# A change to a kernel

A Trainium2 kernel in raw Bass. Each change is traced through the code before it is run; then its result is given, and at the end why.

## The inputs

From the reference program:

~~~python
kernel_name = 'mk_gps_d1_gnn_r8_09e7db'
~~~

The reference program's inputs, by name, type and shape:

~~~text
x: float32 [6250, 512]
src: int32 [100000]
dst: int32 [100000]
L0_gnn_W_src: float32 [512, 512]
L0_gnn_b_src: float32 [512]
L0_gnn_W_dst: float32 [512, 512]
L0_gnn_b_dst: float32 [512]
L0_gnn_W_val: float32 [512, 512]
L0_gnn_b_val: float32 [512]
L0_gnn_attn_l: float32 [8, 64]
L0_gnn_attn_r: float32 [8, 64]
L0_mix_Wq: float32 [512, 512]
L0_mix_Wk: float32 [512, 512]
L0_mix_Wv: float32 [512, 512]
L0_mix_Wo: float32 [512, 512]
L0_mix_omega_q: float32 [64, 64]
L0_mix_omega_k: float32 [64, 64]
L0_ffn_gate_w: float32 [1, 512, 8]
L0_ffn_experts: float32 [8, 512, 512]
~~~

## The kernel

This version passes the check below. Parts that the changes do not touch are left out, as marked.

~~~python
import concourse.bass as bass
from concourse import mybir
from contextlib import ExitStack
FP32 = mybir.dt.float32
INT32 = mybir.dt.int32
BF16 = mybir.dt.bfloat16
ALU = mybir.AluOpType
ACT = mybir.ActivationFunctionType
AX = mybir.AxisListType
N, D = 6250, 512
E = 100000
H, F = 8, 64
P = 125
T = N // P
ET = E // P
KC = D // 128
GT = 2 * P
G = N // GT
C = H // 2
NCH = 16
CL = E // NCH
CT = CL // P
X = 8
CAP = N // X
SLOT = 112
XT = 7
XR = SLOT * XT
# ... lines 28 to 33 stand in the diff
LOGLAG = 2
EARLY = 5
XW = D + 2
F1 = F + 1
DV = H * F1
NX = XT
AHEAD = 5
XA = X * XT
QN = 4
TS = 10
NOBODY = 1.0e6
TC = 8
TP = ET // TC
HALF = T // 2
TB = 4
NB = -(-CT // TB)
EPS_LN = 1e-5
EPS_PHI = 1e-8
FCLAMP = 50.0
FAR = -1.0e30
BITS = 30
SINK = 8
SCALE = F ** -0.5
def block_tiles(k):
    return NCH * (min(TB * k + TB, CT) - TB * k)
def logits_by(k):
    return sum(block_tiles(j) for j in range(k, NB, 2))
class Steps:
    def __init__(self, eng, sem, passed=None):
        self.passed = passed
        self.eng, self.sem, self.base, self.n, self.i, self.per = eng, sem, 0, 0, 0, 0
    def loop(self, i, per):
        if self.per == 0:
            self.base += self.n
        self.n, self.i, self.per = 0, i, per
    def end(self, trips):
        assert self.n == self.per, (self.n, self.per)
        self.base, self.n, self.i, self.per = self.base + trips * self.per, 0, 0, 0
    def done(self, ins, apart=False):
        self.n += 1
        ins.then_inc(self.sem, 1)
# ... lines 75 to 83 left out
        for n, f in stages:
            if n <= c < T + n:
                f(c - n)
    for c in range(LAG):
        step(c)
    if steps:
        steps.n -= per * LAG
    with eng.Fori(LAG, T) as c:
        if steps:
            steps.loop(c, per)
        for n, f in stages:
            f(c - n)
    if steps:
        steps.end(T)
    for c in range(T, T + LAG):
        step(c)
def rev(a):
    return a[:, ::-1]
def gps_layer(nc, x, srcT, dstT, dst, W_src, b_src, W_dst, b_dst, W_val, b_val, attn_l, attn_r,
              Wq, Wk, Wv, Wo, omega_q, omega_k, gate_w, experts, out):
    ctx = ExitStack()
    with ctx:
        def sb(name, shape, dt=FP32):
            return ctx.enter_context(nc.sbuf_tensor(name, shape, dt))
        def sem(name):
            return ctx.enter_context(nc.semaphore(name))
        def dram(name, shape):
            return nc.dram_tensor(name, shape, FP32, kind="Internal").ap()
        el_tab = dram("el_tab", (N, H))
        er_tab = dram("er_tab", (N, H))
        val_tab = dram("val_tab", (N, DV))
        xm_tab = dram("xm_tab", (N, D))
        er_starts = dram("er_starts", (E, H))
        R1 = sb("R1", [128, 26024])
        R2 = sb("R2", [128, 16384])
        xnT_all = R1[:, 0:KC * N].rearrange("p (k n) -> p k n", k=KC)
        scan_d = R1[:, 0:CL]
        scan_x = R1[:, CL:2 * CL]
        scan_m = R1[:, 2 * CL:3 * CL]
        scan_p = R1[:, 3 * CL:4 * CL + 1]
        acc = R1[0:P, 0:T * XW].rearrange("p (t n) -> p t n", t=T)
# ... lines 125 to 134 stand in the diff
        topf, top_hi, top_lo = [rcnt_[0:TP, TC * k:TC * k + TC] for k in (1, 2, 3)]
        p_starts, t_iota = R2[0:TP, 2500:2500 + P + 1], R2[0:TP, 2700:2700 + T]
        past = R2[0:TP, 0:TC * (P + 1)].rearrange("p (c q) -> p c q", c=TC)
        in_p = R2[0:TP, 1010:1010 + TC * P].rearrange("p (c q) -> p c q", c=TC)
        in_t = R2[0:TP, 2050:2050 + TC * T].rearrange("p (c q) -> p c q", c=TC)
        lt_sb = [R2[0:2 * H, 14592 + GT * s_:14592 + GT * s_ + GT] for s_ in range(2)]
        look = R2[0:P, 0:ET * H]
        exp_w = R2[:, 0:X * KC * D].rearrange("p (e k n) -> p e k n", e=X, k=KC)
        s_wsrc = R2[:, 6400:8448].rearrange("p (k n) -> p k n", k=KC)
        s_wdst = R2[:, 8448:10496].rearrange("p (k n) -> p k n", k=KC)
        s_prod = R2[:, 10496:12544].rearrange("p (k n) -> p k n", k=KC)
        s_al = R2[:, 12544:13056]
        s_ar = R2[:, 13056:13568]
        s_bs = R2[:, 13568:14080]
        s_bd = R2[:, 14080:14592]
        src_i = sb("src_i", [P, ET], INT32)
        dst_i = sb("dst_i", [P, ET], INT32)
        negdst = sb("negdst", [P, ET])
        elr_all = negdst[:, :].rearrange("p (a t h) -> p a t h", a=2, h=H)
        ident = sb("ident", [128, 128])
        ones = sb("ones", [128, 128])
        halves = sb("halves", [128, 128])
        before = sb("before", [128, 128])
        omk = sb("omk", [128, 128])
        omq = sb("omq", [128, 128])
        half2 = sb("half2", [128, 2])
        bval = R2[0:P, 15632:16144]
        welr = R2[:, 16144:16208].rearrange("p (k n) -> p k n", k=KC)
        belr = R2[0:P, 16208:16224]
        gw = sb("gw", [128, KC, X])
        eps = sb("eps", [128, 1])
# ... lines 166 to 172 stand in the diff
            _, v_ = nc.values_load_multi_w_load_instructions(pairs[0:1, bass.ds(c, 1), 0:2].rearrange("p a n -> p (a n)"), engines=(eng_type,),
                                                             min_val=0, max_val=ET // 2 - 1)
            return v_
        work = sb("work", [128, 6400])
        def wk(a, n):
            return work[:, a:a + n]
        x_in = [wk(1024 * b, 1024).rearrange("p (j n) -> p j n", j=2) for b in range(NXI)]
        ln_st6 = [wk(6144 + 12 * b, 12).rearrange("p (j n) -> p j n", j=2) for b in range(2)]
        ln_mv = [wk(6168 + 4 * b, 4).rearrange("p (j n) -> p j n", j=2) for b in range(2)]
        ln_std = [wk(6176 + 2 * b, 2) for b in range(2)]
        ln_rstd = [wk(6180 + 2 * b, 2) for b in range(2)]
        st6 = wk(4128, 12).rearrange("p (j n) -> p j n", j=2)
        mv = wk(4140, 4).rearrange("p (j n) -> p j n", j=2)
        xT = [wk(1000 * b, 1000).rearrange("p (k n) -> p k n", k=KC) for b in range(2)]
        ts = wk(2000, 1000)
        ts3 = ts.rearrange("p (k n) -> p k n", k=KC)
        ts2 = wk(3000, 1000)
        ts23 = ts2.rearrange("p (k n) -> p k n", k=KC)
        phi = wk(4000, 1024).rearrange("p (j n) -> p j n", j=2)
        vext = wk(5024, 1032).rearrange("p (j c n) -> p j c n", j=2, c=C)
        nk = wk(6056, 16).rearrange("p (j n) -> p j n", j=2)
        vout = R2[0:P, 14592:14592 + 2 * DV].rearrange("p (j n) -> p j n", j=2)
        vout4 = vout.rearrange("p j (h f) -> p j h f", h=H)
        xm = [wk(1024 * b, 1024).rearrange("p (j n) -> p j n", j=2) for b in range(2)]
        rq = wk(2048, 1000)
        attnT = [wk(3048 + 1000 * b, 1000).rearrange("p (k n) -> p k n", k=KC) for b in range(2)]
        targets = [work[0:P, 5048 + 512 * b:5560 + 512 * b].rearrange("p (g c h) -> p g c h", c=NCH, h=H) for b in range(2)]
        ends, chunk_of, spread = wk(3700, 4), wk(3704, NCH), wk(3720, 4 * NCH).rearrange("q (k c) -> q k c", k=NCH)
        candv, cfl, last_max, spare = wk(3784, 2 * NCH), wk(3816, 2), wk(3820, NB), wk(5500, TB * P)
        onehot = [wk(2112 + 128 * s, P) for s in range(2)]
        absd = [wk(2368 + 128 * s, P) for s in range(2)]
        iota_f = wk(2624, P)
        one125 = wk(2750, 1)
        zrow = wk(2752, D)
        thr = wk(3266, 1)
        cmp = wk(3272, ET // 2)
        cnt = wk(3674, 2)
        xmb = wk(0, 4 * D).rearrange("p (j n) -> p j n", j=4)
        xn2b = wk(5500, D)
        stds = wk(6024, 2)
        den = wk(4150, H)
        xT6 = wk(4200, 500)
        xT63 = xT6.rearrange("p (k n) -> p k n", k=KC)
        gK, gA, gB, sel, win, pre, cnt_t, keep = [work[0:P, a_:a_ + T * X]
                                                  for a_ in (5100, 2600, 2200, 3000, 3400, 4000, 4400, 5500)]
        gT, hits = wk(5900, 4 * P), wk(3000, 4 * P)
        found, trial, miss, trialw = wk(4800, 1), wk(4802, 1), wk(4804, 1), wk(4810, P)
        same = omk
        slot_s = sb("slot_s", [P, T], INT32)
        slot_g = sb("slot_g", [P, T], INT32)
        noff = sb("noff", [P, T])
        tb = [sb(f"tb{i}", [P, T]) for i in range(3)]
        sm = sb("sm", [P, 8, X])
        smi = sb("smi", [NCH, 1, 1], INT32)
        xsn = [work[0:SLOT, D * s:D * (s + 1)] for s in range(2)]
        xsT = [work[:, 1024 + 448 * s:1472 + 448 * s] for s in range(2)]
        xs = [R1[0:SLOT, D * q:D * (q + 1)] for q in range(NX)]
        ys = [R1[0:SLOT, D * (NX + q):D * (NX + q + 1)] for q in range(NX)]
        hot_b = R1[0:P, 8192:8192 + T * SLOT].rearrange("p (t b) -> p t b", t=T)
        hot_a = R1[0:P, 14000:14000 + T * QN * XA].rearrange("p (t q a) -> p t q a", t=T, q=QN)
        qty = work[0:P, 1920:1920 + T * QN].rearrange("p (t q) -> p t q", q=QN)
        xst = work[0:SLOT, 2200:2200 + QN * XA]
# ... lines 235 to 240 stand in the diff
            return ps[0:rows, b + k // 2, (k % 2) * GT + lo:(k % 2) * GT + lo + n]
        names = """elr_params omega_params xn_ready xnT_ready elr_ready idx_loaded val_params proj_params consts_ready
            row_ready er_zeroed er_ready heads_in el_written pe_passed lt_psum lt_copied ln_var ln_std elr_psum v_psum vg_read lq_psum wo_loaded er_started ert_loaded xm_ready wo_psum
            attn_ready sp_passed xm_back x1_ready x1_kept
            block_summed experts_loaded y_ready xs_normed xs_transposed
            pool_step pool_passed tops_loaded node_ready tops_below tops_psum looked_up_a looked_up_b starts_moved chunk_er iota_ready
            weights_kept tile_free vals_ready slots_ready hots_ready hots_psum onehot_free acc_free welr_ready
            xn_transposed fq_read kt_psum lq_read vg_psum v_copied fk_read fk_psum kt_copied qt_psum
            phi_ready kv_added kv_psum qt_copied fq_psum kvb_ready phiq_ready qkv_psum el_added spread_ready cand_psum fold_psum fold_kept targets_ready seg_t_psum negdst_ready
            f_psum cmp_ready hi_psum weights_ready weights_psum hi_ready msg_ready onehot_ready xT6_ready
            gate_read gate_psum xn2_ready xn2_transposed col_ready col_psum cnt_ready cnt_psum pre_ready
            pre_psum gA_ready gT_psum xsT_copied y_psum act_step var_ready std_ready kexp_done qexp_done dst_t_copied
            er_t_copied shifted dve_step dve_passed dve_misc""".split()
        S = {n: sem(n) for n in names}
        logits_in = [sem(f"logits_in{q}") for q in range(2)]
        x_loaded = [sem(f"x_loaded{b}") for b in range(NXI)]
        xT_loaded = [sem(f"xT_loaded{b}") for b in range(2)]
        val_written = [sem(f"val_written{j}") for j in range(2)]
        xm_in = [sem(f"xm_in{j}") for j in range(2)]
        xm_out = [sem(f"xm_out{j}") for j in range(2)]
        gathered = [sem(f"gathered{q}") for q in range(PAIRS)]
        xs_loaded = [sem(f"xs_loaded{q}") for q in range(NX)]
        out_written = [sem(f"out_written{q}") for q in range(NX)]
        def by_tile(tab):
            return tab.rearrange("(p t) n -> p t n", t=T)
        def tile_rows(tab, t):
            return by_tile(tab)[:, bass.ds(t, 1), :].rearrange("p a n -> p (a n)")
        def pair_rows(tab, g):
            return by_tile(tab)[:, bass.ds(2 * g, 2), :]
        def rows(tab, t):
            return tab[bass.ds(t * P, P), :]
        block = ctx.enter_context(nc.Block())
        @block.sync
        def _(sp_):
            eng = sp_
            wv4 = "(k p) n -> p k n"
            def load_x(g):
                if g >= NXI:
                    eng.wait_ge(S["xn_transposed"], g - NXI + 1)
                eng.dma_start(x_in[g % NXI][0:P, :, :], by_tile(x)[:, 2 * g:2 * g + 2, :]).then_inc(x_loaded[g % NXI], 16)
            el_v, er_v = by_tile(el_tab), by_tile(er_tab)
# ... lines 282 to 286 left out
            with nc.allow_non_contiguous_dma(reason="32-byte rows"):
# ... lines 288 to 304 left out
                eng.dma_start(er_starts.rearrange("(p a r) h -> p a (r h)", p=P, a=16),
                              blank.unsqueeze(1).to_broadcast([P, 16, 400])).then_inc(S["er_zeroed"], 16)
# ... lines 307 to 310 left out
            def load_xT(g, b, used):
                if used is not None:
                    eng.wait_ge(S["v_psum"], used)
                eng.dma_start(xT[b], xnT_all[:, :, bass.ds(g * GT, GT)]).then_inc(xT_loaded[b], 16)
# ... lines 315 to 339 left out
            eng.dma_start(R2[0:P, 8448:8448 + ET * H], er_starts.rearrange("(p r) h -> p (r h)", p=P)).then_inc(S["ert_loaded"], 16)
# ... lines 341 to 357 left out
            def load_xm(t):
                hold(S["xm_back"], 16 * t)
                eng.dma_start(xmb[0:P, bass.ds(t % 4, 1), :].rearrange("p a n -> p (a n)"), rows(xm_tab, t)).then_inc(S["xm_back"], 16)
            def store_x1(t):
                hold(S["x1_ready"], t + 1)
                hold(S["x1_kept"], 16 * t)
                eng.dma_start(rows(out, t), acc[:, bass.ds(t, 1), 0:D].rearrange("p a n -> p (a n)")).then_inc(S["x1_kept"], 16)
# ... lines 365 to 381 left out
        def _(eng):
# ... lines 383 to 407 left out
            for t in range(T):
                eng.indirect_dma_start(out=look[:, P * t:P * t + P].bitcast(INT32), out_offset=None, in_=dst.rearrange("(a b) -> a b", b=P),
                                       in_offset=bass.IndirectOffsetOnAxis(ap=slot_g[:, t:t + 1], axis=0))\
# ... lines 411 to 414 left out
            def gather_logits(k):
                if k + 2 < NB:
                    eng.wait_ge(logits_in[k % 2], 16 * logits_by(k + 2))
                for g in range(TB * k, min(TB * k + TB, CT)):
                    for c in range(NCH):
                        t = c * CT + g
                        eng.indirect_dma_start(out=ELP[:, g, c, :], out_offset=None, in_=el_tab[:, :],
                                               in_offset=bass.IndirectOffsetOnAxis(ap=src_i[:, t:t + 1], axis=0)).then_inc(logits_in[k % 2], 16)
            for k in range(NB - 1, NB - 1 - EARLY, -1):
                gather_logits(k)
            eng.wait_ge(S["heads_in"], 32)
            eng.indirect_dma_start(out=sm[0:NCH, 0, :], out_offset=None, in_=er_tab[:, :],
                                   in_offset=bass.IndirectOffsetOnAxis(ap=smi[0:NCH, 0, 0:1], axis=0)).then_inc(S["chunk_er"], 16)
# ... lines 428 to 430 left out
            for t in range(T):
                eng.indirect_dma_start(out=er_starts[:, :], out_offset=bass.IndirectOffsetOnAxis(ap=slot_s[:, t:t + 1], axis=0),
                                       in_=elr_all[:, 1, t, :], in_offset=None,
                                       bounds_check=E - 1, oob_is_err=False).then_inc(S["er_started"], 16)
            for k in range(NB - 1 - EARLY, -1, -1):
# ... lines 436 to 438 left out
            eng.wait_ge(S["er_t_copied"], NB)
# ... lines 440 to 449 left out
            def gather_pair(u):
                for s in range(2):
                    eng.indirect_dma_start(out=ring[:, (2 * u + s) % RING, :], out_offset=None, in_=val_tab[:, :],
                                           in_offset=bass.IndirectOffsetOnAxis(ap=src_i[:, 2 * u + s:2 * u + s + 1], axis=0))\
                        .then_inc(gathered[u % PAIRS], 16)
            def report(u):
                eng.wait_ge(gathered[u % PAIRS], 32 * (u // PAIRS + 1))
                eng.sem_inc(S["vals_ready"], 2)
            for u in range(ET // 2):
# ... lines 459 to 462 left out
            for u in range(ET // 2 - BEHIND, ET // 2):
# ... lines 464 to 466 left out
            def read_rows(n):
# ... lines 468 to 470 left out
                eng.indirect_dma_start(out=xs[q], out_offset=None, in_=out[:, :],
                                       in_offset=bass.IndirectOffsetOnAxis(ap=xs_tok[:, n:n + 1], axis=0),
# ... lines 473 to 475 left out
            for n in range(XA):
                q = n % NX
                eng.wait_ge(S["y_ready"], n + 1)
                eng.indirect_dma_start(out=out[:, :], out_offset=bass.IndirectOffsetOnAxis(ap=xs_tok[:, n:n + 1], axis=0),
# ... lines 480 to 484 left out
        def _(pe):
            pe.sem_inc(S["tile_free"], RING - 1)
# ... lines 487 to 505 left out
            def logits(g, s):
# ... lines 507 to 511 left out
                for k in range(KC):
                    last = mm(ps[0:2 * H, 4 + s, 0:GT], welr[:, k, :], xnT_all[:, k, bass.ds(g * GT, GT)], k == 0, k == KC - 1)
                last.then_inc(S["lt_psum"], 1)
            def turn_back(g, s):
# ... lines 516 to 521 left out
                for j in range(2):
                    last = pe.transpose(ps[0:P, 6 + s, 16 * j:16 * j + 16], lt_sb[s][:, j * P:j * P + P], ident[0:2 * H, 0:2 * H])
# ... lines 524 to 605 left out
            def sums_of_keys(g, b):
                if not isinstance(g, int) or g >= 2:
                    pe.wait_ge(S["attn_ready"], g - 1)
                for c in range(C):
                    last = mm(chunk(2 * b, c, 0, GT), kob[:, c, :], xnT_all[:, c, bass.ds(g * GT, GT)])
# ... lines 611 to 639 left out
            for k in range(NB):
# ... lines 641 to 648 left out
            mm(ps[0:T, 4, 0:ET // 2], ones[0:1, 0:T], negdst[0:1, :].rearrange("p (u s) -> p u s", s=2)[:, :, 0]).then_inc(S["f_psum"], 1)
            for k in range(NB - 1, -1, -1):
                if k < NB - 2:
                    pe.wait_ge(S["el_added"], NB - 2 - k)
                else:
                    pe.wait_ge(S["dst_t_copied"], NB)
                pe.wait_ge(logits_in[k % 2], 16 * logits_by(k))
                turn_block(ELP, k, k % 2)
            pe.wait_ge(S["er_t_copied"], NB)
# ... lines 658 to 661 left out
            for k in range(NB):
                pe.wait_ge(S["weights_ready"], k + 1)
                if k >= 2:
                    pe.wait_ge(S["weights_kept"], k - 1)
# ... lines 666 to 669 left out
            pe.wait_ge(S["weights_kept"], NB)
            zb16 = zrow.bitcast(BF16)
            def block_sums(c):
# ... lines 673 to 675 left out
                halves_of = [ps[0:P, bass.ds(2 * a + k, 1), 0:DV // 2].rearrange("p a n -> p (a n)") for k in range(2)]
                for o_ in halves_of:
                    mm(o_, zb16[0:1, 0:P], zb16[0:1, 0:DV // 2], True, False)
                def tiles(u, lastone):
                    for s in range(2):
# ... lines 681 to 683 left out
                        row = ring[:, bass.ds((2 * u + s) % RING, 1), :].rearrange("p a n -> p (a n)")
                        m = mm(halves_of[0], onehot[s][0:P, :], row[:, 0:DV // 2], False, stop)
                        if not lastone:
                            m.then_inc(S["tile_free"], 1)
                        mm(halves_of[1], onehot[s][0:P, :], row[:, DV // 2:DV], False, stop).then_inc(S["onehot_free"], 1)
# ... lines 689 to 737 left out
            def product(n, s, e_):
                pe.wait_ge(S["xsT_copied"], n + 1)
                pe.wait_ge(S["y_ready"], max(n - 1, 0) if isinstance(n, int) else n - 1)
                for k in range(KC):
                    last = mm(ps[0:SLOT, 6 + s, :], xsT[s][:, k * SLOT:k * SLOT + SLOT],
                              exp_w[:, bass.ds(e_, 1), k, :].rearrange("p a n -> p (a n)"), k == 0, k == KC - 1)
# ... lines 744 to 755 left out
        def _(act):
            st = Steps(act, S["act_step"])
            fn = act.activation
# ... lines 759 to 771 left out
            def deviation(g, s):
                act.wait_ge(S["ln_var"], g + 1)
                fn(ln_std[s][0:P, :], ln_mv[s][0:P, :, 1], ACT.Sqrt, bias=eps[0:P, :]).then_inc(S["ln_std"], 1)
            def copy_xT(g, s):
                act.wait_ge(S["xn_transposed"], g + 1)
                fn(xnT_all[:, :, bass.ds(g * GT, GT)].rearrange("p (b q) n -> p b q n", q=2),
                   two(2 * s).rearrange("p b (q n) -> p b q n", q=2), ACT.Copy).then_inc(S["xnT_ready"], 1)
            def copy_lt(g, s):
# ... lines 780 to 782 left out
                fn(lt_sb[s], ps[0:2 * H, 4 + s, 0:GT], ACT.Copy).then_inc(S["lt_copied"], 1)
            def copy_logits(g, s):
                act.wait_ge(S["elr_psum"], g + 1)
                fn(elr_all[:, :, bass.ds(2 * g, 2), :], ps[0:P, 6 + s, 0:32].rearrange("p (j a h) -> p a j h", j=2, a=2), ACT.Copy)\
# ... lines 787 to 806 left out
            def group(g):
                act.wait_ge(S["kt_psum"], g + 1)
                act.wait_ge(S["phiq_ready"], g)
                fn(ts, two(0), ACT.Copy, scale=SCALE).then_inc(S["kt_copied"], 1)
                fn(ts2, two(0), ACT.Square, scale=SCALE).then_inc(S["kt_copied"], 1)
                def v_copy(j):
                    act.wait_ge(S["v_psum"], 2 * g + j + 1)
                    act.wait_ge(S["kv_psum"], g)
                    fn(vext[0:P, j, :, 0:128], ps[0:P, 3, :].rearrange("p (c n) -> p c n", c=C), ACT.Copy).then_inc(S["v_copied"], 1)
                v_copy(0)
                for j in range(2):
                    act.wait_ge(S["fk_read"], 4 * g + 2 * j + 2)
                    fn(phi[0:P, j, :], phi[0:P, j, :], ACT.Exp).then_inc(S["kexp_done"], 1)
                    fn(nk[0:P, j, :], nk[0:P, j, :], ACT.Exp, scale=-0.5).then_inc(S["kexp_done"], 1)
                act.wait_ge(S["qt_psum"], g + 1)
                act.wait_ge(S["fk_psum"], 2 * g + 2)
                fn(ts, two(0), ACT.Copy, scale=SCALE).then_inc(S["qt_copied"], 1)
                fn(ts2, two(0), ACT.Square, scale=SCALE).then_inc(S["qt_copied"], 1)
                v_copy(1)
                act.wait_ge(S["fq_read"], g + 1)
                fn(ts, ts, ACT.Exp).then_inc(S["qexp_done"], 1)
                act.wait_ge(S["lq_read"], g + 1)
                fn(ts2, ts2, ACT.Exp, scale=-0.5).then_inc(S["qexp_done"], 1)
            def trip(g):
                group(g)
            trips(act, G, trip)
            act.wait_ge(S["fold_psum"], 1)
            fn(kvb, ps[:, 6, :].rearrange("p (c n) -> p c n", c=C), ACT.Copy).then_inc(S["fold_kept"], 1)
            act.wait_ge(S["fold_psum"], 2)
            fn(w_o, ps[:, 0:C, :], ACT.Copy).then_inc(S["fold_kept"], 1)
            by_block = negdst[:, :].rearrange("p (c g) -> p g c", g=CT)
            def spread_targets(k):
                n = min(TB, CT - TB * k)
                fn(targets[k % 2][:, 0:n, :, :], by_block[:, TB * k:TB * k + n, :].unsqueeze(3).to_broadcast([P, n, NCH, H]), ACT.Copy)\
                    .then_inc(S["targets_ready"], 1)
            act.wait_ge(S["negdst_ready"], 1)
            for k in range(2):
                spread_targets(k)
            def store_xm(g, b):
                act.wait_ge(S["xm_ready"], 2 * g + 2)
                act.dma_start(pair_rows(xm_tab, g), xm[b][0:P, :, :]).then_inc(xm_out[b], 16)
            def trip(i):
                store_xm(2 * i, 0)
                store_xm(2 * i + 1, 1)
            trips(act, G // 2, trip)
            store_xm(G - 1, 0)
            act.wait_ge(S["attn_ready"], G)
            m3 = scan_m.rearrange("q (p g) -> q g p", g=CT)
            for k in range(NB):
                act.wait_ge(S["seg_t_psum"], 2 * k + 1)
                if k + 2 < NB:
                    spread_targets(k + 2)
                act.wait_ge(S["seg_t_psum"], 2 * k + 2)
                n = min(TB, CT - TB * k)
                fn(m3[:, TB * k:TB * k + n, :], ps[:, 2 + k % 2, 0:n * P].rearrange("q (g p) -> q g p", g=n), ACT.Copy).then_inc(S["er_t_copied"], 1)
            ew_v = EW.rearrange("p (c g) h -> p g c h", c=NCH)
            def keep_weights(k):
                act.wait_ge(S["weights_psum"], k + 1)
                n = min(TB, CT - TB * k)
                fn(ew_v[:, TB * k:TB * k + n, :, :], ps[0:P, 6 + k % 2, 0:n * 128].rearrange("p (g c h) -> p g c h", g=n, c=NCH), ACT.Copy)                    .then_inc(S["weights_kept"], 1)
            for k in range(NB):
                act.wait_ge(S["shifted"], k + 1)
                x_ = scan_x[:, TB * k * P:min(TB * k * P + TB * P, CL)]
                fn(x_, x_, ACT.Exp).then_inc(S["weights_ready"], 1)
                if k >= 1:
                    keep_weights(k - 1)
# ... lines 873 to 878 stand in the diff
                    fn(absd[s][0:P, :], iota_f[0:P, :], ACT.Abs, bias=negdst[:, bass.ds(2 * u + s, 1)]).then_inc(S["act_step"], 1)
# ... lines 880 to 885 stand in the diff
                fn(xT6, ps[:, 4, 0:500], ACT.Copy).then_inc(S["xT6_ready"], 1)
            def block_onehots(c):
                lo, hi = pairs_of(mybir.EngineType.Activation, c)
# ... lines 889 to 894 stand in the diff
                act.wait_ge(S["act_step"], 2 * (hi + c) + 2 + c + 1)
                if not isinstance(c, int) or c < T - 1:
                    onehots(hi, c + 1)
                return hi
            def copy_sums(c, hi):
                act.wait_ge(S["onehot_free"], 2 * (hi + c) + 2 + 2)
                a = c % 2
                sums = ps[0:P, bass.ds(2 * a, 2), 0:DV // 2].rearrange("p k (h f) -> p k h f", f=F1)
                fn(acc[:, bass.ds(c, 1), 0:D].rearrange("p a (k h f) -> p (a k) h f", k=2, f=F), sums[:, :, :, 0:F], ACT.Copy)\
                    .then_inc(S["block_summed"], 1)
                fn(accd[:, bass.ds(c, 1), :].rearrange("p a (k h) -> p (a k) h", k=2), sums[:, :, :, F], ACT.Copy)\
                    .then_inc(S["acc_free"], 1)
            def deviation2(t):
                act.wait_ge(S["var_ready"], t + 1)
                fn(stds[0:P, bass.ds(t % 2, 1)], acc[:, bass.ds(t, 1), D + 1:D + 2].rearrange("p a n -> p (a n)"), ACT.Sqrt, bias=eps[0:P, :])\
                    .then_inc(S["std_ready"], 1)
            onehots(0, 0)
            def last_xn2(c):
                if isinstance(c, int) and c >= T - 4:
                    copy_xn2(c)
            staggered(act, ((0, lambda c: copy_sums(c, block_onehots(c))), (2, deviation2), (4, last_xn2)))
            def trip(i):
                for s in range(2):
                    n = 2 * i + s
                    act.wait_ge(S["xs_transposed"], n + 1)
                    act.wait_ge(S["y_psum"], max(n - 1, 0) if isinstance(n, int) else n - 1)
                    fn(xsT[s], ps[:, 4 + s, 0:KC * SLOT], ACT.Copy).then_inc(S["xsT_copied"], 1)
            trips(act, X * XT // 2, trip)
        @block.vector
        def _(v):
            st = Steps(v, S["dve_step"], S["dve_passed"])
            node, start, nxt, tmp = noff[:, :], tb[0][:, :], tb[1][:, :], tb[2][:, :]
            def first_tile():
                v.wait_ge(S["node_ready"], 1)
                v.wait_ge(S["tops_loaded"], 16)
                st.done(v.tensor_copy(topf, tops))
                st.done(v.tensor_tensor(out=past, in0=topf.unsqueeze(2).to_broadcast([TP, TC, P + 1]),
                                        in1=p_starts.unsqueeze(1).to_broadcast([TP, TC, P + 1]), op=ALU.is_lt))
                st.done(v.tensor_reduce(out=top_hi, in_=past[:, :, 1:P + 1], axis=AX.X, op=ALU.add))
                st.done(v.scalar_tensor_tensor(out=top_lo, in0=top_hi, scalar=float(T), in1=topf, op0=ALU.mult, op1=ALU.add))
                st.done(v.tensor_scalar(top_lo, top_lo, float(-N), None, ALU.add))
                st.done(v.tensor_tensor(out=in_p, in0=past[:, :, 1:P + 1], in1=past[:, :, 0:P], op=ALU.subtract))
                st.done(v.tensor_tensor(out=in_t, in0=top_lo.unsqueeze(2).to_broadcast([TP, TC, T]),
                                        in1=t_iota.unsqueeze(1).to_broadcast([TP, TC, T]), op=ALU.is_lt))
# ... lines 939 to 943 left out
            def first_edge(lo, hi, sem_):
# ... lines 945 to 948 left out
                st.done(v.tensor_tensor(out=l3, in0=i3, in1=node[:, lo:hi].unsqueeze(2).to_broadcast([P, n_, P]), op=ALU.is_lt))
# ... lines 950 to 979 left out
            def fold_logit_weights():
                v.wait_ge(S["elr_params"], 96)
                for w_, a_, o_ in ((s_wsrc, s_al, 0), (s_wdst, s_ar, H)):
                    st.done(v.tensor_tensor(out=s_prod, in0=w_, in1=a_.unsqueeze(1).to_broadcast([128, KC, D]), op=ALU.mult))
                    st.done(v.tensor_reduce(out=welr[:, :, o_:o_ + H], in_=s_prod.rearrange("p k (h f) -> p k h f", h=H), axis=AX.X, op=ALU.add))
                for b_, a_, o_ in ((s_bs, s_al, 0), (s_bd, s_ar, H)):
                    st.done(v.tensor_tensor(out=b_, in0=b_, in1=a_, op=ALU.mult))
                    st.done(v.tensor_reduce(out=belr[:, o_:o_ + H], in_=b_[0:P, :].rearrange("p (h f) -> p h f", h=H), axis=AX.X, op=ALU.add))
                st.done(v.tensor_tensor(out=belr[:, 0:H], in0=belr[:, 0:H], in1=belr[:, H:2 * H], op=ALU.add))
                v.sem_inc(S["welr_ready"], 1)
            def add_bias():
                v.wait_ge(S["elr_ready"], G)
                er_ = elr_all[:, 1, :, :]
                v.tensor_tensor(out=er_, in0=er_, in1=belr[:, 0:H].unsqueeze(1).to_broadcast([P, T, H]), op=ALU.add).then_inc(S["er_ready"], 1)
# ... lines 994 to 1019 left out
            st.done(v.memset(vout4[:, :, :, F:F1], 1.0))
            v.wait_ge(S["val_params"], 32)
            v.wait_ge(S["consts_ready"], 2)
            def trip(g):
                st.loop(g, 3)
                def values(j):
                    v.wait_ge(S["vg_psum"], 2 * g + j + 1)
                    v.wait_ge(val_written[j], 16 * g)
                    v.tensor_tensor(out=vout4[:, j, :, 0:F], in0=ps[0:P, 2, :].rearrange("p (h f) -> p h f", h=H),
                                    in1=bval.rearrange("p (h f) -> p h f", h=H), op=ALU.add).then_inc(S["vg_read"], 1)
                values(0)
                for j in range(2):
# ... lines 1032 to 1034 left out
                    v.tensor_scalar(nk[0:P, j, :], ps[0:P, 7, 0:H], EPS_PHI * EPS_PHI, None, ALU.max).then_inc(S["fk_read"], 1)
                for j in range(2):
                    v.wait_ge(S["kexp_done"], 4 * g + 2 * j + 2)
                    st.done(v.tensor_scalar(nk[0:P, j, :], nk[0:P, j, :], EPS_PHI, None, ALU.max))
                    p3 = phi[0:P, j, :].rearrange("p (h m) -> p h m", h=H)
                    v.tensor_tensor(out=p3, in0=p3, in1=nk[0:P, j, :].unsqueeze(2).to_broadcast([P, H, F]), op=ALU.mult)\
# ... lines 1041 to 1051 left out
                v.tensor_tensor(out=xnT_all[:, :, bass.ds(g * GT, GT)], in0=ts3, in1=ts23, op=ALU.mult).then_inc(S["phiq_ready"], 1)
# ... lines 1053 to 1056 left out
            for r in range(2):
                h_ = slice(F * r, F * r + F)
                for c in range(C):
                    v.tensor_copy(kob[h_, c, h_], kv4[h_, c, 128:129].to_broadcast([F, F])).then_inc(S["dve_misc"], 1)
# ... lines 1061 to 1066 left out
            def divide(g, b):
# ... lines 1068 to 1073 left out
                v.tensor_tensor(out=attnT[b], in0=xnT_all[:, :, bass.ds(g * GT, GT)], in1=rq.rearrange("p (k n) -> p k n", k=KC), op=ALU.mult)\
# ... lines 1075 to 1098 left out
            for k in range(NB):
# ... lines 1100 to 1108 left out
            v.wait_ge(S["er_t_copied"], NB)
# ... lines 1110 to 1114 left out
            def columns(k):
                return TB * k * P, min(TB * k * P + TB * P, CL)
            for i, k in enumerate(range(NB - 1, -1, -1)):
                lo, hi = columns(k)
                x_ = scan_x[:, lo:hi]
                v.wait_ge(S["seg_t_psum"], 2 * NB + i + 1)
                v.tensor_tensor(out=x_, in0=x_, in1=ps[:, k % 2, 0:hi - lo], op=ALU.add).then_inc(S["el_added"], 1)
                v.wait_ge(S["el_added"], i + 1)
                st.done(v.scalar_tensor_tensor(out=x_, in0=x_, scalar=0.2, in1=x_, op0=ALU.mult, op1=ALU.max))
                st.done(v.tensor_tensor_scan(out=rev(scan_m[:, lo:hi]), data0=rev(scan_p[:, lo + 1:hi + 1]), data1=rev(x_),
                                             initial=FAR if k == NB - 1 else scan_m[:, hi:hi + 1], op0=ALU.add, op1=ALU.max))
                st.done(v.tensor_tensor_reduce(out=spare[:, 0:hi - lo], in0=scan_d[:, lo:hi], in1=x_, scale=1.0, scalar=3.0 * FAR,
                                               op0=ALU.add, op1=ALU.max, accum_out=last_max[:, k:k + 1]))
            st.done(v.tensor_copy(ends[:, 1:2], scan_m[:, 0:1]))
            st.done(v.tensor_reduce(out=ends[:, 3:4], in_=last_max, axis=AX.X, op=ALU.max))
            st.done(v.tensor_tensor(out=spread, in0=chunk_of.unsqueeze(2).to_broadcast([128, NCH, 4]),
                                    in1=ends.unsqueeze(1).to_broadcast([128, NCH, 4]), op=ALU.mult))
            v.sem_inc(S["spread_ready"], 1)
            v.wait_ge(S["f_psum"], 1)
            v.wait_ge(S["iota_ready"], 1)
            st.done(v.tensor_scalar(cmp[0:T, :], ps[0:T, 4, 0:ET // 2], thr[0:T, :], 0.0, ALU.add, ALU.is_gt))
            st.done(v.tensor_reduce(out=cnt[0:T, 0:1], in_=cmp[0:T, :], axis=AX.X, op=ALU.add))
            st.done(v.tensor_scalar(cnt[0:T, 1:2], cnt[0:T, 0:1], -1.0, 0.0, ALU.add, ALU.max))
            v.sem_inc(S["cmp_ready"], 1)
            v.wait_ge(S["cand_psum"], 1)
            cd = ps[:, 2, 0:4 * NCH].rearrange("q (k b) -> q k b", b=2)
            for side in range(2):
                st.done(v.tensor_scalar(candv, cd[:, :, 0], ends[:, 2 * side:2 * side + 1], FAR, ALU.not_equal, ALU.mult))
                st.done(v.tensor_tensor(out=candv, in0=candv, in1=cd[:, :, 1], op=ALU.add))
                st.done(v.tensor_reduce(out=cfl[:, side:side + 1], in_=candv, axis=AX.X, op=ALU.max))
            v.wait_ge(S["hi_psum"], 1)
            st.done(v.memset(pairs[0:1, 0, 0:1], 0))
            v.tensor_copy(pairs[0:1, :, 1], ps[0:1, 5, 0:T]).then_inc(S["dve_misc"], 1)
            st.done(v.tensor_copy(pairs[0:1, 1:T, 0], ps[0:1, 5, 0:T - 1]))
            v.wait_ge(S["dve_misc"], 2 * C + 2)
            v.sem_inc(S["hi_ready"], 1)
            for k in range(NB):
                lo, hi = columns(k)
                m_, x_ = scan_m[:, lo:hi], scan_x[:, lo:hi]
                st.done(v.tensor_tensor_scan(out=m_, data0=scan_p[:, lo:hi], data1=m_, initial=cfl[:, 0:1] if k == 0 else scan_m[:, lo - 1:lo],
                                             op0=ALU.add, op1=ALU.max))
                st.done(v.scalar_tensor_tensor(out=m_, in0=scan_d[:, lo:hi], scalar=cfl[:, 1:2], in1=m_, op0=ALU.add, op1=ALU.max))
# ... lines 1157 to 1166 stand in the diff
                with v.If(lo < hi):
                    with v.Fori(lo, hi) as u:
                        messages(u + 1)
            def read_gates(t):
                v.wait_ge(S["gate_psum"], t + 1)
                v.tensor_scalar(gK[:, bass.ds(t * X, X)], ps[0:P, 6, 0:X], 1e-10, None, ALU.max).then_inc(S["gate_read"], 1)
            def slot_of(t):
                return xmb[0:P, bass.ds(t % 4, 1), :].rearrange("p a n -> p (a n)")
            def x1_row(t, lo, hi):
                return acc[:, bass.ds(t, 1), lo:hi].rearrange("p a n -> p (a n)")
            def norm_x1(t):
                v.wait_ge(S["std_ready"], t + 1)
                st.done(v.reciprocal(x1_row(t, D + 1, D + 2), stds[0:P, bass.ds(t % 2, 1)]))
                v.wait_ge(S["xn2_transposed"], t)
                v.tensor_scalar(xn2b[0:P, :], x1_row(t, 0, D), x1_row(t, D, D + 1), x1_row(t, D + 1, D + 2), ALU.subtract, ALU.mult)\
                    .then_inc(S["xn2_ready"], 1)
            def make_x1(t):
                v.wait_ge(S["acc_free"], t + 3)
                a1 = x1_row(t, 0, D)
                st.done(v.tensor_scalar(den[0:P, :], accd[:, bass.ds(t, 1), :].rearrange("p a n -> p (a n)"), 1e-16, None, ALU.max))
                st.done(v.reciprocal(den[0:P, :], den[0:P, :]))
                v.wait_ge(S["block_summed"], t + 1)
                a3 = a1.rearrange("p (h f) -> p h f", h=H)
                st.done(v.tensor_tensor(out=a3, in0=a3, in1=den[0:P, :].unsqueeze(2).to_broadcast([P, H, F]), op=ALU.mult))
                v.wait_ge(S["xm_back"], 16 * (t + 1))
                v.tensor_tensor(out=a1, in0=slot_of(t), in1=a1, op=ALU.add).then_inc(S["x1_ready"], 1)
                v.wait_ge(S["x1_ready"], t + 1)
                v.sem_inc(S["dve_passed"], 1)
                st.done(v.bn_stats(out=st6[0:P, 0, :], in_=a1), apart=True)
                st.done(v.bn_aggr(out=mv[0:P, 0, :], in_=st6[0:P, 0, :]))
                v.tensor_copy(x1_row(t, D, D + 2), mv[0:P, 0, :]).then_inc(S["var_ready"], 1)
            messages(0)
            staggered(v, ((0, block_messages), (3, norm_x1), (1, make_x1), (5, read_gates)), st, 6)
            def te(a_):
                return a_.rearrange("p (t e) -> p t e", e=X)
            def et(a_):
                return a_.rearrange("p (t e) -> p e t", e=X)
            def over_t(a_):
                return a_.unsqueeze(1).to_broadcast([P, T, X])
            def over_e(a_):
                return a_.unsqueeze(2).to_broadcast([P, T, X])
            sa, sr, lose = tb[0], tb[1], tb[2]
            v.wait_ge(S["gate_read"], T)
            st.done(v.tensor_copy(qty[:, :, 0:2], acc[:, :, D:D + 2]))
            st.done(v.tensor_scalar(qty[:, :, 3], noff[:, :], float(-ROWS) - NOBODY, None, ALU.add))
            st.done(v.memset(sa[:, :], 1.0))
            def trip(i):
                st.loop(i, 6)
                st.done(v.tensor_tensor(out=te(gB), in0=te(gK), in1=over_e(sa[:, :]), op=ALU.mult))
                st.done(v.tensor_reduce(out=sm[:, 0, :], in_=et(gB), axis=AX.X, op=ALU.add))
                v.sem_inc(S["col_ready"], 1)
                v.wait_ge(S["col_psum"], i + 1)
                st.done(v.reciprocal(sm[:, 2, :], ps[0:P, 0, 0:X]))
                st.done(v.tensor_tensor(out=te(gB), in0=te(gK), in1=over_t(sm[:, 2, :]), op=ALU.mult))
                st.done(v.tensor_reduce(out=sr[:, :], in_=te(gB), axis=AX.X, op=ALU.add))
                st.done(v.reciprocal(sa[:, :], sr[:, :]))
            trips(v, SINK, trip)
            st.end(SINK)
            st.done(v.tensor_tensor(out=te(gA), in0=te(gB), in1=over_e(sa[:, :]), op=ALU.mult))
            v.sem_inc(S["gA_ready"], 1)
            tail = T * X - 3 * 128
            trial_i, miss_i = trial.bitcast(INT32), miss.bitcast(INT32)
            st.done(v.memset(gT[:, 3 * P:4 * P], -1.0))
            st.done(v.memset(trial_i, 1 << (BITS - 1)))
            v.wait_ge(S["gT_psum"], 1)
            v.tensor_copy(gT[:, 0:3 * P], ps[:, 1, 0:3 * P]).then_inc(S["dve_misc"], 1)
            v.tensor_copy(gT[0:tail, 3 * P:4 * P], ps[0:tail, 1, 3 * P:4 * P]).then_inc(S["dve_misc"], 1)
            v.wait_ge(S["dve_misc"], 2 * C + 4)
            for i in range(BITS):
                b = BITS - 1 - i
                v.tensor_scalar(hits, gT, trial, 0.0, ALU.is_ge, ALU.add, accum_out=found).then_inc(S["cnt_ready"], 1)
                v.wait_ge(S["cnt_psum"], i + 1)
                st.done(v.tensor_scalar(miss_i, ps[:, 2, 0:1], float(CAP), float(1 << b), ALU.is_lt, ALU.mult))
                st.done(v.scalar_tensor_tensor(out=trial_i, in0=miss_i, scalar=(1 << b) >> 1, in1=trial_i,
                                               op0=ALU.bitwise_or, op1=ALU.bitwise_xor))
            v.tensor_copy(trialw[0:X, :], trial[0:X, :].to_broadcast([X, P])).then_inc(S["cnt_ready"], 1)
# ... lines 1243 to 1287 left out
            for k in range(T // TS):
                t_ = slice(TS * k, TS * k + TS)
                st.done(v.tensor_tensor(out=hot_a[:, t_, 0, :], in0=sl_a[:, t_].unsqueeze(2).to_broadcast([P, TS, XA]),
                                        in1=iota_b[:, 0:XA].unsqueeze(1).to_broadcast([P, TS, XA]), op=ALU.is_equal))
                for q in range(QN - 1, 0, -1):
                    v.tensor_tensor(out=hot_a[:, t_, q, :], in0=hot_a[:, t_, 0, :],
                                    in1=qty[:, t_, q].unsqueeze(2).to_broadcast([P, TS, XA]), op=ALU.mult).then_inc(S["dve_misc"], 1)
                v.wait_ge(S["dve_misc"], 2 * C + 4 + (QN - 1) * (k + 1))
                st.done(v.tensor_tensor(out=hot_a[:, t_, 0, :], in0=hot_a[:, t_, 0, :],
                                        in1=qty[:, t_, 0].unsqueeze(2).to_broadcast([P, TS, XA]), op=ALU.mult))
                st.done(v.tensor_tensor(out=hot_b[:, t_, :], in0=sl_b[:, t_].unsqueeze(2).to_broadcast([P, TS, SLOT]),
                                        in1=iota_b.unsqueeze(1).to_broadcast([P, TS, SLOT]), op=ALU.is_equal))
# ... lines 1300 to 1304 left out
            def of_slot(q, n):
                return xst[:, bass.ds(XA * q + n, 1)]
# ... lines 1307 to 1332 left out
def kernel(**inputs):
# ... lines 1334 to 1340 left out
    for name in ("src", "dst"):
        laid[name + "T"] = _np.ascontiguousarray(_np.asarray(inputs[name]).reshape(ET, P).T)
# ... lines 1343 to 1350 left out
~~~

## The check

Each version is built for the chip and then run in the instruction-level simulator with its race detector on. The run must end, and the outputs must be finite and agree with the reference within bounds. A version can fail by a data race, a semaphore race, a deadlock, NaN or inf, wrong values, a read of memory that it has not written, or a refusal by the build. The simulator fills memory that was never written with NaN and refuses most reads of bytes that still belong to an earlier tile. The race detector takes semaphore waits and drains, with what follows from them, as order. Queue order serves between TensorE's matmuls and transposes, except in the row-tile case below; on another engine it does not order a compute instruction's write after an earlier compute instruction's read, whatever the distance. It also counts as data races, when nothing orders them, two engines on one PSUM bank and 32-partition quadrant, reads included; two matmuls from different row tiles of one tiling mode into one bank and quadrant; and two Pool instructions in which different Q7 cores both read or both write the same 16 partitions, the cores being counted from each operand's start partition. A wait on an engine's compute instruction covers its earlier compute instructions. Most reads of SBUF or PSUM bytes last written under another tensor's name are refused, padding included.

## Change 1, to the kernel above

~~~diff
--- before.py
+++ after.py
@@ -28,6 +28,8 @@
 ROWS = X * XR
 RING = 16
 PAIRS = RING // 2
+WPAIRS = 32
+WAHEAD = 12
 BEHIND = 3
 LAG = 5
 NXI = 6
@@ -125,10 +127,12 @@
         rcnt = sb("rcnt", [P, T])
         rcnt_ = rcnt[:, :]
         EW = R2[0:P, 0:ET * H].rearrange("p (t h) -> p t h", h=H)
+        EW2 = R2[0:P, 0:ET * H + WAHEAD * 2 * H].rearrange("p (u h) -> p u h", h=2 * H)
+        RINGLO = ET * H + WAHEAD * 2 * H
         WS = [R2[:, 6400 + 2048 * i:8448 + 2048 * i].rearrange("p (k n) -> p k n", k=KC) for i in range(4)]
         w_vg, w_k, w_v, w_q = WS
         w_o = WS[0]
-        ring = R2[0:P, 6400:6400 + RING * DV].rearrange("p (s n) -> p s n", s=RING)
+        ring = R2[0:P, RINGLO:RINGLO + RING * DV].rearrange("p (s n) -> p s n", s=RING)
         ELP = R2[0:P, 0:ET * H].rearrange("p (g c h) -> p g c h", c=NCH, h=H)
         ert = R2[0:P, 8448:8448 + ET * H].rearrange("p (g c h) -> p g c h", c=NCH, h=H)
         tops = rcnt_[0:TP, 0:TC].bitcast(INT32)
@@ -166,7 +170,7 @@
         kvb = R1[:, 25000:25512].rearrange("p (c n) -> p c n", c=C)
         kob = R1[:, 25512:26024].rearrange("p (c n) -> p c n", c=C)
         blank = R1[0:P, 25000:25000 + 400]
-        accd = R2[0:P, 14720:14720 + T * H].rearrange("p (t h) -> p t h", t=T)
+        accd = R2[0:P, RINGLO + RING * DV:RINGLO + RING * DV + T * H].rearrange("p (t h) -> p t h", t=T)
         kvacc = sb("kvacc", [128, 2, 258])
         pairs = sb("pairs", [1, T, 4], INT32)
         def pairs_of(eng_type, c):
@@ -235,6 +239,8 @@
         xs_tok = work[0:SLOT, 2430:2430 + XA].bitcast(INT32)
         iota_b = work[0:P, 4940:4940 + SLOT]
         ps = ctx.enter_context(nc.psum_tensor("ps", [128, 8, 512], FP32))
+        weights = ps[0:P, 5, :].rearrange("p (s h) -> p s h", h=H)
+        weights2 = ps[0:P, 5, :].rearrange("p (u h) -> p u h", h=2 * H)
         def two(b, rows=128):
             return ps[0:rows, b:b + 2, 0:500]
         def chunk(b, k, lo, n, rows=128):
@@ -873,6 +879,8 @@
             keep_weights(NB - 1)
             act.wait_ge(S["iota_ready"], 1)
             act.wait_ge(S["hi_ready"], 1)
+            act.wait_ge(S["weights_kept"], NB)
+            fn(weights2[:, 0:WAHEAD + 1, :], EW2[:, 0:WAHEAD + 1, :], ACT.Copy).then_inc(S["weights_kept"], WAHEAD + 1)
             def onehots(u, c):
                 for s in range(2):
                     k2 = 2 * (u + c) + s
@@ -880,6 +888,9 @@
                     act.wait_ge(S["act_step"], k2 + c + 1)
                     act.wait_ge(S["onehot_free"], k2 + 1)
                     fn(onehot[s][0:P, :], absd[s][0:P, :], ACT.Relu, scale=-1.0, bias=1.0).then_inc(S["onehot_ready"], 1)
+            def weights_to_psum(u):
+                fn(weights2[:, bass.ds(u % WPAIRS, 1), :].rearrange("p a h -> p (a h)"),
+                   EW2[:, bass.ds(u, 1), :].rearrange("p a h -> p (a h)"), ACT.Copy).then_inc(S["weights_kept"], 1)
             def copy_xn2(t):
                 act.wait_ge(S["xn2_transposed"], t + 1)
                 act.wait_ge(S["gate_psum"], t)
@@ -889,6 +900,7 @@
                 with act.If(lo < hi):
                     with act.Fori(lo, hi) as u:
                         onehots(u + 1, c)
+                        weights_to_psum(u + 1 + WAHEAD)
                 if not isinstance(c, int) or c >= 4:
                     copy_xn2(c - 4)
                 fn(iota_f[0:P, :], iota_f[0:P, :], ACT.Identity, bias=one125[0:P, :]).then_inc(S["act_step"], 1)
@@ -1157,10 +1169,11 @@
                 v.tensor_tensor(out=x_, in0=x_, in1=m_, op=ALU.subtract).then_inc(S["shifted"], 1)
             v.wait_ge(S["weights_kept"], NB)
             def messages(u):
+                v.wait_ge(S["weights_kept"], NB + u + 1)
                 for s in range(2):
                     v.wait_ge(S["vals_ready"], 2 * u + s + 1)
                     r3 = ring[:, bass.ds((2 * u + s) % RING, 1), :].rearrange("p a (h f) -> p (a h) f", h=H)
-                    w_ = EW[:, bass.ds(2 * u + s, 1), :].rearrange("p a h -> p (a h)").unsqueeze(2).to_broadcast([P, H, F1])
+                    w_ = weights[:, bass.ds((2 * u + s) % (2 * WPAIRS), 1), :].rearrange("p a h -> p (a h)").unsqueeze(2).to_broadcast([P, H, F1])
                     v.tensor_tensor(out=r3, in0=r3, in1=w_, op=ALU.mult).then_inc(S["msg_ready"], 1)
             def block_messages(c):
                 lo, hi = pairs_of(mybir.EngineType.DVE, c)
~~~

### Trace

1. The diff, hunk by hunk.
 - Constants: WPAIRS = 32, WAHEAD = 12.
 - Views: EW2 (R2 columns 0 to 6592, pairs of 16). RINGLO = 6400 + 192 = 6592. `ring` moves from 6400..14720 to 6592..14912.
 - `accd` moves from 14720..15120 to 14912..15312.
 - New PSUM views `weights` and `weights2` over bank 5, partitions 0 to 124.
 - ScalarE: a wait on `weights_kept` at NB, one copy of 13 pairs into bank 5, with an increment of 13.
 - ScalarE: `weights_to_psum(u)`, one pair copied to slot u % 32, increment 1. It is called in the loop after `onehots(u + 1, c)` with u + 1 + 12.
 - VectorE: `messages(u)` waits `weights_kept` at NB + u + 1 and reads its weights from bank 5 instead of EW.

2. Space and overlap of the moved views. R2 has 16384 columns, and the new end is 15312. The ring's new tail 14720..14912 lies over `vout` (14592..15632) and over the end of `ert` (8448..14848). The old ring already lay over 14592..14720 of both. The gather queue has `eng.wait_ge(S["er_t_copied"], NB)` before `gather_pair`, and ScalarE raises that after the turned `ert` blocks have been read. The source `val_tab` was stored from `vout`, so a gather must follow those stores; the exact wait is in lines left out. `accd` stays inside the old `vout` range and clear of `bval` at 15632. No collision is shown.

3. Does EW2 read unwritten columns? With ET // 2 = 400 pairs and `max_val=ET // 2 - 1`, hi is at most 399, so u + 1 is at most 399 and the largest pair read is 411, columns 6576..6592. EW2 has 6592 / 16 = 412 pairs, so the index is in range. Columns 6400..6592 belong to WS[0], last written through `fn(w_o, ps[:, 0:C, :], ACT.Copy)` under the same tensor R2. The bytes are written and finite, and pairs 400 to 411 are never used as weights. The new ring starts at 6592, so no gather touches them. This closes.

4. Operand rules. The ScalarE copies go SBUF to PSUM in FP32, which is a 4-byte write. `weights2` has 512 / 16 = 32 pairs, exactly one bank. The VectorE multiply has r3 in SBUF and w_ in PSUM, so there is one PSUM tensor input, within the limit. The increment of 13 on one compute instruction is unusual. The Trainium skill says compute semaphores increment by 1, and nothing printed shows a builder refusal, so a small doubt about the build remains.

5. Counts by hand, with NB = ceil(50 / 4) = 13. After `keep_weights` the semaphore is 13. The block copy lifts it to 26 with pairs 0 to 12 in slots 0 to 12. `messages(0)` needs 14 and `messages(12)` needs 26, so both pass at once. `messages(13)` needs 27, which follows the first trip's `weights_to_psum(13)`. In a middle trip, u + 1 = 200 copies pair 212 to slot 20 and makes the value 226, while `messages(200)` needs 214. At the end, u + 1 = 399 gives 425, and `messages(399)` needs 413. Only ScalarE raises this semaphore. No hang and no ambiguous count arise here.

6. Is slot reuse safe? Writing pair v + 12 overwrites pair v - 20. ScalarE reaches it after `act.wait_ge(S["onehot_free"], k2 + 1)` for pair v, so TensorE has passed tiles within a few of 2v. TensorE's wait on `msg_ready` is in lines left out, but its operand is the scaled ring row, so `messages(v - 20)` would be finished well before. The bytes of one slot are therefore not in dispute.

7. Earlier users of bank 5. TensorE writes the pair bounds into `ps[0:1, 5, 0:T]`, VectorE copies them out, waits `dve_misc`, and increments `hi_ready`. ScalarE waits `hi_ready` before the block copy. That handover is ordered. The later gate work uses banks 4 and 6, and the sums of blocks use banks 0 to 3.

8. Does ScalarE's write to bank 5 ever run beside VectorE's read of bank 5? The rule to test is by bank and quadrant, not by slot. The Trainium skill's PSUM page says that two engines on the same bank and 32-partition quadrant collide even at different columns, and that ScalarE against VectorE is included. Both accesses cover partitions 0 to 124, which is all four quadrants, and both sit in bank 5.

9. Follow the first trips. The value is 26 after the block copy. VectorE runs `messages(0)` and then `messages(1)`, waiting on `vals_ready` (the gathers) and on `weights_kept` at 15, already met. ScalarE in trip u = 0 runs `onehots(1, 0)` and then `weights_to_psum(13)`, writing slot 13. Its only waits are `act_step` and `onehot_free`. These tell it that TensorE has consumed some earlier one-hots, hence that messages of about pair 0 are done. They do not cover `messages(1)` or `messages(2)`.

10. Is there an order the other way? `messages(1)` to `messages(12)` need no increment from any `weights_to_psum`, so VectorE is not held behind it. In general `messages(v + 1)` waits for the copy made in trip v - 11, while the copy of pair v + 12 is issued in trip v. The ring's `tile_free` lets VectorE run up to about eight pairs ahead of TensorE, while ScalarE is tied to TensorE through two one-hot buffers. So the read of pair v + 1 and the write of pair v + 12 have no wait path between them in either direction. The same holds at v = 200 and at v = 380. The twelve-pair lead that separates the slots is exactly what removes the order.

11. Could the per-block waits close it? `make_x1` waits `acc_free`, and TensorE alternates banks by `2 * a + k`, once per block. Inside a block of about eight pairs there is nothing. The two streams remain unordered on bank 5.

12. Weighing. The values would be right if no collision were counted, since counts, slots and bounds agree. The unordered ScalarE write and VectorE read of bank 5, over the same quadrants, occur on nearly every pair. The forecast is a data race by PSUM bank conflict, met at the first trips of the message loop. A build refusal of the increment of 13 is a distant second.

Verdict before the run: it fails with a data race (chance of passing: 4 in 100).

### Result

The version failed with a data race.

~~~text
PsumBankConflict: PSUM bank conflict (core 0): Activation WRITE(ps) and the earlier DVE READ(ps) both use PSUM bank 5, partitions 0-31, and nothing orders them: the earlier instruction is DVE instruction #875 and engine Activation is only synchronized with DVE instructions through #869.
Prior Instruction I-12791 : DVE TensorTensor out=[dt.float32@R2_set:R[DVE_tmp_12800][[16384, 125], [1, 520]]] in=[dt.float32@R2_set:R[DVE_tmp_12800][[16384, 125], [1, 520]], dt.float32@ps_set:R[DVE_tmp_12810][[4096, 125], [1, 8], [0, 65]]] op=AluOpType.mult  update:S[msg_ready]++1
Current Instruction I-10926 : ACT Activation out=[dt.float32@ps_set:R[Activation_tmp_10924][[4096, 125], [1, 16]]] in=[dt.float32@R2_set:R[Activation_tmp_10914][[16384, 125], [1, 16]], 0, 1, 0] func=ActivationFunctionType.Copy  update:S[weights_kept]++1
~~~

## Trying a fix

Steps 8 to 10 found this: the Activation Copy that increments `weights_kept` and the earlier DVE `tensor_tensor` #875 that increments `msg_ready` share bank 5, with Activation ordered only through DVE #869. Each copy needs an order on both sides, after `messages(v - 1)` and before `messages(v)`.

~~~diff
--- before.py
+++ after.py
@@ -901,4 +901,5 @@
                     with act.Fori(lo, hi) as u:
                         onehots(u + 1, c)
+                        act.wait_ge(S["msg_ready"], 2 * u + 2)
                         weights_to_psum(u + 1 + WAHEAD)
                 if not isinstance(c, int) or c >= 4:
@@ -1170,5 +1171,5 @@
             v.wait_ge(S["weights_kept"], NB)
             def messages(u):
-                v.wait_ge(S["weights_kept"], NB + u + 1)
+                v.wait_ge(S["weights_kept"], NB + u + WAHEAD + 1)
                 for s in range(2):
                     v.wait_ge(S["vals_ready"], 2 * u + s + 1)
~~~

The block copy gives 26, which `messages(0)` needs. The trip of pair v waits for 2v messages, copies pair v + 12 and gives 26 + v, which `messages(v)` needs. Every bank 5 access is then ordered in both directions. The new risk is a cycle: `onehots(v, c)` needs only pair v - 1 consumed, so none shows at the printed places. TensorE and gather waits in left-out lines, or a second hidden fault, keep some doubt. Chance of passing: 84 in 100.

The patched version passed the check.

The pass bears out that the bank 5 accesses are ordered with both hunks in place, and that neither a cycle nor a second fault follows in the simulator; the patched version was not run on a chip. This cures the fault. It gives up the overlap of `weights_to_psum` with the multiplies: the twelve pairs remain a distance between slots, not slack for ScalarE. Neither hunk was tested alone, and `onehot_free` likely implies the `msg_ready` wait already, through TensorE's own wait on `msg_ready` in the left-out lines.

## Why change 1 failed

The check and the Trainium skill's PSUM page both set the rule by bank and quadrant, whatever the columns, so the 32 slots protect the data but not the bank. Before the change `messages` read its weights from `EW` in SBUF, after one wait for all of `keep_weights`, and no ScalarE write ran beside it in PSUM.

A chip would be harmed if the accesses overlap: the PSUM page measures ScalarE against VectorE as `PSUM_COLLISION`, status 1004, with colliding reads returning mostly wrong data.

The trace in hindsight. The forecast was right. Steps 8 to 10 decided it, and they hold. Recounted for the failing version: `messages(12)` needs 13 + 13 = 26, the copy of pair 212 leaves 13 + 213 = 226, the last copy leaves 13 + 412 = 425, and 6592 / 16 = 412 pairs. In the patched version `messages(200)` needs that 226 and `messages(399)` that 425.

The result settles step 4's doubt about the build: the increment of 13 was accepted, since the run reached the simulator, and the patched version keeps it and passes. The message does not confirm step 12's "on nearly every pair"; it shows one pair of accesses.

Step 2 rested on left-out lines for the `val_tab` stores, and step 6 for TensorE's wait on `msg_ready`. The patched version moves neither the ring nor `accd`, so its pass bears out both placements in the simulator.

To carry over. When operands are staged through a PSUM bank by one engine and read by another, check order by bank and quadrant, not by slot alone. A lead of several slots can be the very thing that leaves a later write and an earlier read unordered.
